# A change to a kernel

A Trainium2 kernel in raw Bass. Each change is traced through the code before it is run; then its result is given, and at the end why.

## The inputs

From the reference program:

~~~python
kernel_name = 'mk_seq_preln_d1_jaxref_r8_7d34bc'
_drawn_inputs = setup_inputs
def setup_inputs(seed: int=0):
    np.random.seed(seed)
    _w = jnp.asarray
    def _L0_attn_setup():
        import jax, jax.numpy as jnp
        import numpy as np
        key = jax.random.key(seed)
        k1, k2, k3 = jax.random.split(key, 3)
        N, S, D = (8, 256, 128)
        x = jax.random.normal(k1, (N, S, D), dtype=jnp.float32)
        std = np.sqrt(2.0 / D).astype(np.float32)
        w_lhs = jax.random.normal(k2, (1, 1, D), dtype=jnp.float32) * std
        w_rhs = jax.random.normal(k3, (1, 1, D), dtype=jnp.float32) * std
        return {'x': x, 'w_lhs': w_lhs, 'w_rhs': w_rhs}
    _L0_attn_in = _L0_attn_setup()
    def _L0_ffn_setup():
        import math
        import jax, jax.numpy as jnp
        import numpy as np
        TOP_K = 2
        _GELU_C = math.sqrt(2.0 / math.pi)
        def gelu_new(x):
            return 0.5 * x * (1.0 + jnp.tanh(_GELU_C * (x + 0.044715 * x * x * x)))
        key = jax.random.key(seed)
        ks = jax.random.split(key, 6)
        B, T, C, E, H = (2, 256, 128, 8, 512)
        s_in = 1.0 / math.sqrt(C)
        s_hid = 1.0 / math.sqrt(H)
        return {'x': jax.random.normal(ks[0], (B, T, C), dtype=jnp.float32), 'router_w': jax.random.normal(ks[1], (E, C), dtype=jnp.float32) * s_in, 'w_fc': jax.random.normal(ks[2], (E, C, H), dtype=jnp.float32) * s_in, 'b_fc': jax.random.normal(ks[3], (E, H), dtype=jnp.float32) * 0.02, 'w_proj': jax.random.normal(ks[4], (E, H, C), dtype=jnp.float32) * s_hid, 'b_proj': jax.random.normal(ks[5], (E, C), dtype=jnp.float32) * 0.02}
    _L0_ffn_in = _L0_ffn_setup()
    _d = {'L0_attn_x': _L0_attn_in['x'], 'L0_attn_w_lhs': _L0_attn_in['w_lhs'], 'L0_attn_w_rhs': _L0_attn_in['w_rhs'], 'L0_ffn_router_w': _L0_ffn_in['router_w'], 'L0_ffn_w_fc': _L0_ffn_in['w_fc'], 'L0_ffn_b_fc': _L0_ffn_in['b_fc'], 'L0_ffn_w_proj': _L0_ffn_in['w_proj'], 'L0_ffn_b_proj': _L0_ffn_in['b_proj']}
    _x0 = _d['L0_attn_x']
    _d['L0_attn_x'] = jax.random.normal(jax.random.fold_in(jax.random.key(seed), 1), (4, 1024, 128), dtype=_x0.dtype)
    del _x0
    return _d
def setup_inputs(seed=0):
    import zlib
    import numpy as np
    out = dict(_drawn_inputs(seed))
    spreads = {}
    factors = {'L0_ffn_b_fc': 6.116, 'L0_ffn_b_proj': 4.093}
    for name, (base, spread) in spreads.items():
        noise = np.random.default_rng([zlib.crc32(name.encode()), seed]).standard_normal(out[name].shape)
        drawn = base * np.exp(spread * noise) if base else spread * noise
        out[name] = jnp.asarray(drawn.astype(out[name].dtype))
    for name, factor in factors.items():
        out[name] = (out[name] * factor).astype(out[name].dtype)
    return out
~~~

## The kernel

This version passes the check below. Parts that the changes do not touch are left out, as marked.

~~~python
import math
from contextlib import ExitStack
import concourse.bass as bass
from concourse import mybir
P = 128
F32 = mybir.dt.float32
F32R = mybir.dt.float32r
F16 = mybir.dt.float16
U32 = mybir.dt.uint32
I32 = mybir.dt.int32
ALU = mybir.AluOpType
ACT = mybir.ActivationFunctionType
AX_X = mybir.AxisListType.X
# ... lines 14 to 19 stand in the diff
    E = router_wT.shape[1]
    HID = w_fc.shape[2]
    HC = HID // P
    B = 4
    BT = NT // B
    S = BT * P
    N = NT * P
    K = 2
    ROW = D + 2
    H = 2
    W = H * P
    NB = 8
    NTILES = -(-((K * N + E * (W - 1)) // W) // NB) * NB
    assert (K * 2 * S - E * (W - 1)) // W >= NB and (K * 3 * S - E * (W - 1)) // W >= 2 * NB
    GROUPS = [slice(0, NB), slice(NB, 2 * NB), slice(2 * NB, NTILES)]
# ... lines 35 to 37 left out
    SPARE = K * N + E * W
    results = nc.dram_tensor("results", [SPARE + NTILES * W, D], F32, kind="Internal").ap()
    assert D == P and NT % (B * 8) == 0 and E == 8
    with ExitStack() as ctx:
        def sb(name, shape, dt):
            return ctx.enter_context(nc.sbuf_tensor(name, shape, dt))
        def sem(name):
            return ctx.enter_context(nc.semaphore(name))
        TU = BT // 2
# ... lines 47 to 65 left out
        ones_r = sb("ones_r", [P, P], F32R)
        inv_sum = sb("inv_sum", [P, 2, TU], F32)
# ... lines 68 to 73 stand in the diff
        neg_mean = sb("neg_mean", [P, 2, TU], F32)
        rstd = sb("rstd", [P, 2, TU], F32)
# ... lines 76 to 89 left out
        wfc_hi = sb("wfc_hi", [P, E, HID], F16)
        wfc_lo = sb("wfc_lo", [P, E, HID], F16)
# ... lines 92 to 115 left out
        taken = sb("taken", [P, BT + 1, E], F16)
        rank = sb("rank", [P, BT, E], F32)
        slot_f = sb("slot_f", [P, BT, K], F32)
        slot = sb("slot", [P, NT, K], I32)
        next_slot = sb("next_slot", [P, E], F32)
        row_id = sb("row_id", [P, NT, K], F32)
        before = sb("before", [P, P], F16)
        ones16 = sb("ones16", [P, P], F16)
        stage = sb("stage", [P, 2, BT, K, ROW], F32)
# ... lines 125 to 131 stand in the diff
        tile_id = sb("tile_id", [P, NTILES], F32)
        past = sb("past", [P, NTILES, E], F32)
# ... lines 134 to 145 left out
        turn_experts = sb("turn_experts", [P, NTILES // NB], I32)
        tile_start = sb("tile_start", [P, NTILES], I32)
# ... lines 148 to 153 left out
        xT = h_all[:, 0:NH * W].bitcast(F16).rearrange("p (a n) -> p a n", a=NH)
        biased = h_all[:, NH * W:2 * NH * W].rearrange("p (a h d) -> p a h d", a=NH, h=H)
# ... lines 156 to 158 left out
        result_row = [sb(f"result_row{a}", [P, H], I32) for a in range(NR)]
# ... lines 160 to 162 left out
        av_ps = ctx.enter_context(nc.psum_tensor("av_ps", [P, 2, 512], F32))
        att = av_ps[:, :, :].rearrange("p a (t c) -> p (a t) c", t=2)
        def rank_at(b):
            return bank[1][:, 0:(BT + 1) * E] if b + 1 < B else av_ps[:, 1, 256:256 + (BT + 1) * E]
# ... lines 167 to 170 left out
        w_in = sem("w_in")
        wfc_in = sem("wfc_in")
# ... lines 173 to 178 stand in the diff
        spread_made = sem("spread_made")
        mean_turned = sem("mean_turned")
# ... lines 181 to 224 left out
        ranks_made = sem("ranks_made")
        ranks_kept = sem("ranks_kept")
# ... lines 227 to 231 left out
        dve_chain = sem("dve_chain")
# ... lines 233 to 238 left out
        table_made = sem("table_made")
# ... lines 240 to 297 left out
        def make_table(eng, link, settle, group, parts=(0, 1)):
            of = GROUPS[group]
            last_group = group + 1 == len(GROUPS)
            n = of.stop - of.start
            k_, e_, row, last = tile_id[:, of], of_expert[:, of], tile_row[:, of], tile_last[:, of]
            if 0 in parts:
# ... lines 304 to 326 stand in the diff
                link(eng.tensor_scalar(last_row[:, :], count[:, :], float(-W), 0.0, ALU.add, ALU.max))
                yield
                settle()
                for i in range(3):
                    w = 1 << i
                    eng.tensor_copy(ends[i + 1][:, 0:w], ends[i][:, 0:w])
                    link(eng.tensor_tensor(ends[i + 1][:, w:E], ends[i][:, w:E], ends[i][:, 0:E - w], ALU.add))
                    yield
                    settle()
                link(eng.tensor_tensor(first[:, :], ends[3][:, :], ends[0][:, :], ALU.subtract))
                yield
                settle()
            if 1 in parts:
                link(eng.tensor_tensor(past[:, of, :], per(k_, n), over(ends[3][:, :], n), ALU.is_ge))
                yield
                settle()
                if group == 0:
                    link(eng.tensor_scalar(offset[:, :], first[:, :], float(-W), None, ALU.mult))
                    yield
                    settle()
                else:
                    link(eng.tensor_tensor(offset[:, :], used[:, :], first[:, :], ALU.subtract))
                    yield
                    settle()
                    link(eng.tensor_scalar(offset[:, :], offset[:, :], float(W), None, ALU.mult))
                    yield
                    settle()
                link(eng.tensor_reduce(e_, past[:, of, :], AX_X, ALU.add))
                yield
                settle()
                link(eng.tensor_scalar(e_, e_, float(E - 1), None, ALU.min))
# ... lines 358 to 362 left out
                link(eng.tensor_tensor(expert_row[:, of, :], past[:, of, :], over(offset[:, :], n), ALU.mult))
                yield
                settle()
                link(eng.tensor_tensor(past[:, of, :], past[:, of, :], over(last_row[:, :], n), ALU.mult))
                yield
                settle()
                link(eng.tensor_reduce(row, expert_row[:, of, :], AX_X, ALU.add))
                yield
                settle()
                link(eng.tensor_reduce(last, past[:, of, :], AX_X, ALU.add))
                yield
                settle()
                link(eng.scalar_tensor_tensor(out=row, in0=k_, scalar=float(W), in1=row, op0=ALU.mult, op1=ALU.add))
# ... lines 376 to 380 left out
                link(eng.tensor_tensor(skipped[:, of], row, last, ALU.subtract))
                yield
                settle()
                link(eng.tensor_scalar(row, k_, ends[3][:, E - 1:E], float(W), ALU.is_ge, ALU.mult))
                yield
                settle()
                link(eng.tensor_tensor(skipped[:, of], skipped[:, of], row, ALU.add))
# ... lines 388 to 393 left out
                link(eng.tensor_tensor(spare_row[:, of, :], spare_row[:, of, :], spare[:, of, :], ALU.mult))
                yield
                settle()
                link(eng.scalar_tensor_tensor(out=row, in0=e_, scalar=float(N), in1=last, op0=ALU.mult, op1=ALU.add))
# ... lines 398 to 400 left out
                link(eng.tensor_tensor(digits[:, turns, :], e_.rearrange("p (i a) -> p i a", a=NB),
                                       digit[:, :].unsqueeze(1).to_broadcast([P, n // NB, NB]), ALU.mult))
                yield
                settle()
                link(eng.tensor_reduce(turn_number[:, turns], digits[:, turns, :], AX_X, ALU.add))
# ... lines 406 to 410 left out
                if not last_group:
                    link(eng.tensor_scalar(offset[:, :], first[:, :], float(NB), None, ALU.min))
                    yield
                    settle()
                    link(eng.tensor_scalar(taken_now[:, :], ends[3][:, :], float(NB), None, ALU.min))
                    yield
                    settle()
                    if group == 0:
                        link(eng.tensor_tensor(used[:, :], taken_now[:, :], offset[:, :], ALU.subtract))
                    else:
                        link(eng.tensor_tensor(taken_now[:, :], taken_now[:, :], offset[:, :], ALU.subtract))
                        yield
                        settle()
                        link(eng.tensor_tensor(used[:, :], used[:, :], taken_now[:, :], ALU.add))
                    yield
                    settle()
                eng.tensor_copy(tile_start[:, of], row).then_inc(table_made, 1)
# ... lines 428 to 430 left out
        def later(i, least=1):
            return not isinstance(i, int) or i >= least
# ... lines 433 to 462 left out
        DIGIT = E.bit_length() - 1
        def no_experts(first):
            pass
        def expert_loader(engine, of):
            def load_digits(turn):
                return engine.value_load(turn_experts[0:1, bass.ds(turn, 1)], min_val=0, max_val=E ** NB - 1)
            def load_experts(first):
                if isinstance(first, int) and first == NTILES:
# ... lines 471 to 473 left out
                if isinstance(first, int) and first == 0:
# ... lines 475 to 480 left out
        def up_ps(a, c):
            return sc_ps[:, 2 * (a % 2) + c // 2, (c % 2) * W:(c % 2 + 1) * W]
# ... lines 483 to 491 left out
        def _(sp):
# ... lines 493 to 506 left out
            sp.wait_ge(table_made, 1)
            def more_dispatched(group):
                sp.wait_ge(dispatched[group - 1], 16 * K * 2 * BT)
                sp.wait_ge(table_made, group + 1)
            def load(k, a):
                start = sp.value_load(tile_start[0:1, bass.ds(k, 1)], min_val=0, max_val=E * N - W)
                if later(k, NB):
                    if isinstance(k, int) and k < NB + 3:
                        sp.wait_ge(stepped, turned_at(k - NB))
                    sp.wait_ge(row_made, k - NB + 2)
                sp.dma_start(xs[a], slots[bass.ds(start, W), :].rearrange("(p h) r -> p h r", h=H)).then_inc(xs_in[a], 16)
# ... lines 518 to 529 left out
        def _(pool):
# ... lines 531 to 545 left out
            for a in range(NB):
                ins = pool.memset(digit[:, a:a + 1], float(E ** a))
# ... lines 548 to 550 left out
            pool.iota(spare[:, :, :], pattern=[[W, NTILES], [1, H]], base=SPARE, channel_multiplier=H,
# ... lines 552 to 563 left out
            def scale(u):
# ... lines 565 to 567 left out
                pool.tensor_scalar(neg_mean[:, u % 2, :], moments[:, u % 2, :, 0], -1.0, 1.0, ALU.mult, ALU.mult).then_inc(mean_turned, 1)
# ... lines 569 to 575 left out
                pool.tensor_tensor(shift[:, u % 2, :], neg_mean[:, u % 2, :], rstd[:, u % 2, :], ALU.mult).then_inc(shift_made, 1)
            def scale_ln2(u):
                mine = rstd2[:, (u // 2) % 2, (u % 2) * TU:(u % 2 + 1) * TU]
                pool.wait_ge(ln2_moments, u + 1)
                pool.tensor_scalar(neg_mean2[:, u % 2, :], moments2[:, u % 2, :, 0], -1.0, 1.0, ALU.mult, ALU.mult).then_inc(ln2_mean, 1)
# ... lines 581 to 588 left out
                pool.tensor_tensor(shift2[:, u % 2, :], neg_mean2[:, u % 2, :], mine, ALU.mult).then_inc(ln2_shift, 1)
            def low_part(i):
                raw, hi, lo = piece(i)
                pool.wait_ge(w_scaled, i + 1)
                pool.tensor_tensor(lo, raw, hi, ALU.subtract).then_inc(w_split, 1)
            EMPTY_PIECES = -(-E * H * ROW // HID)
            def clear_empty():
# ... lines 596 to 598 left out
                pool.iota(empty[:, :, :, D], pattern=[[W, E], [1, H]], base=K * N, channel_multiplier=H,
                          allow_small_or_imprecise_dtypes=True).then_inc(empty_made, 1)
            def store_empty(half):
                pool.wait_ge(empty_made, 2)
                first = slots.rearrange("(e n) r -> e n r", e=E)[:, 0:W, :].rearrange("e (p h) r -> p e (h r)", h=H)
                of = slice(half * E // 2, (half + 1) * E // 2)
                pool.dma_start(first[:, of, :], empty[:, of, :, :].rearrange("p e h r -> p e (h r)")).then_inc(emptied, 16)
            def dispatch(b, i):
                t, k = divmod(i, K)
                n = b * BT + t
                pool.wait_ge(h2lo_made, n + 1)
                pool.wait_ge(meta_made, b + 1)
                if n == 0:
                    pool.wait_ge(emptied, 32)
                pool.indirect_dma_start(out=slots[:, :], out_offset=bass.IndirectOffsetOnAxis(ap=slot[:, n, k:k + 1], axis=0),
                                        in_=stage[:, b % 2, t, k, :], in_offset=None).then_inc(dispatched[b % 2], 16)
            def gate_powers(b):
                pool.wait_ge(gap_made, b + 1)
                if b >= 1:
                    pool.wait_ge(slots_made, 4 * b)
                pool.tensor_tensor(gate2[:, :], euler[:, :], gap[:, :], ALU.pow).then_inc(gate_exp, 1)
# ... lines 620 to 622 left out
            SCATTERS = K * BT
            assert len(PACE_OWN) + len(PACE_MAX) + len(PACE_NEXT) == SCATTERS
            def dispatch_own(b, part):
                for i, n in enumerate(PACE_OWN):
# ... lines 627 to 629 left out
                    dispatch(b, i)
            def dispatch_max(b):
                for i, n in enumerate(PACE_MAX):
                    pool.wait_ge(max_made, maxed_at(b + 2, n))
                    dispatch(b, len(PACE_OWN) + i)
            def dispatch_next(b, part):
                for i, n in enumerate(PACE_NEXT):
                    if i // 4 == part:
                        pool.wait_ge(exp_made, exp_at(b + 2, n))
                        dispatch(b, len(PACE_OWN) + len(PACE_MAX) + i)
            for u in range(4):
                scale(u)
            for b in range(B):
# ... lines 643 to 645 left out
                if b >= 2:
                    dispatch_max(b - 2)
                    dispatch_next(b - 2, 0)
                if b >= 1:
                    scale_ln2(2 * b - 1)
                if b == 1:
                    for i in range(3, EMPTY_PIECES):
                        low_part(i)
# ... lines 654 to 671 stand in the diff
                if b + 2 < B:
                    scale(2 * b + 4)
                    scale(2 * b + 5)
# ... lines 675 to 687 stand in the diff
                pool.wait_ge(row_made, k + 1)
                pool.wait_ge(gated_made, k + 1)
# ... lines 690 to 692 left out
            def step(k, a):
                for i in LAST_SCATTERS.get(k, ()):
                    dispatch(B - 1, i)
# ... lines 696 to 701 left out
        def _(act):
# ... lines 703 to 731 left out
            def make_h2(u, t):
                act.wait_ge(ln2_shift, u + 1)
                b = u // 2
                n = token_tile(u, t)
                if u >= 1:
                    act.wait_ge(h2lo_made, n - TU + 1)
                if b >= 2:
                    act.wait_ge(dispatched[b % 2], 16 * K * BT * (b // 2))
                scale = rstd2[:, b % 2, (u % 2) * TU + t:(u % 2) * TU + t + 1]
                bias = shift2[:, u % 2, t:t + 1]
                act.activation(h2[:, t, :], res[:, n, :], ACT.Identity, bias=bias, scale=scale).then_inc(h2_made, 1)
                high = stage[:, b % 2, (u % 2) * TU + t, :, :].bitcast(F16)[:, :, 0:D]
                act.activation(high, res[:, n, :].unsqueeze(1).to_broadcast([P, K, D]), ACT.Identity,
                               bias=bias, scale=scale).then_inc(h2hi_made, 1)
            def split_weights(i):
                raw, hi, lo = piece(i)
                if i == 0:
                    act.wait_ge(scales_made, 1)
                act.activation(hi, raw, ACT.Copy, scale=scale_up[:, 0:1])
                act.activation(raw, raw, ACT.Copy, scale=scale_up[:, 0:1]).then_inc(w_scaled, 1)
# ... lines 752 to 759 left out
            for b in range(B):
                if b == 1:
                    split_weights(0)
                    split_weights(1)
                keep_again(b, 0)
                if b == 1:
                    split_weights(2)
                keep_again(b, 1)
                if b >= 1:
                    make_h2(2 * b - 2, 0)
                    make_h2(2 * b - 2, 1)
                keep_again(b, 2)
                if b >= 1:
                    make_h2(2 * b - 2, 2)
                keep_again(b, 3)
                keep_rows(2 * b)
                for n in range(BT):
                    exponent(b, n)
                    if n == 0 and b >= 1:
                        make_h2(2 * b - 2, 3)
                    if n in (1, 2, 3, 4) and b + 1 < B:
                        u, t = divmod(2 * (n - 1), TU)
                        normalise(2 * b + 2 + u, t)
# ... lines 783 to 790 stand in the diff
                keep_rows(2 * b + 1)
                for n in range(BT, EXPS):
                    if n == BT + 2 and b + 1 < B:
                        high_parts(2 * b + 2)
# ... lines 795 to 802 stand in the diff
                if isinstance(k, int) and k < 2:
                    act.wait_ge(first_turned, k + 1)
                else:
                    act.wait_ge(stepped, turned_at(k))
                act.activation(xT[:, a % NH, :], bank[a % 2][:, :].bitcast(F16)[:, 0:2 * W], ACT.Copy).then_inc(xT_made, 1)
# ... lines 808 to 815 left out
                ins.then_inc(gelu_done, 1)
            def step(k, a):
                if tile_there(k + 2):
# ... lines 819 to 834 stand in the diff
                o = bank[u % 2 if u < 2 else 0]
                for t in range(TU):
# ... lines 837 to 844 left out
            def score(b, n):
# ... lines 846 to 850 left out
                pe.matmul(o, q_hi[:, a, rows], hT_hi[:, a, cols], start=True, stop=False, skip_group_check=True)
                pe.matmul(o, q_hi[:, a, rows], hT_lo[:, a, cols], start=False, stop=False, skip_group_check=True)
                mm = pe.matmul(o, q_lo[:, a, rows], hT_hi[:, a, cols], start=False, stop=True, skip_group_check=True)
# ... lines 854 to 860 left out
            def shift_scores(n):
                pe.matmul(exp_source(n), ones_r[:, :], neg_rows[:, :], start=False, stop=True, skip_group_check=True).then_inc(shifted, 1)
            def spread_rows():
                pe.matmul(bank[1][:, :], ones_r[:, :], neg_rows[:, :], start=True, stop=True, skip_group_check=True).then_inc(rows_spread, 1)
            def attend(b, n):
                m = EXPS * b + n
                pe.wait_ge(exp_made, m + 1)
                for t in range(TU):
                    mm = pe.matmul(att[:, t, 0:AUG], probT[:, m % RING, t * P:(t + 1) * P], h_aug[:, b % 2, exp_rows(n), :],
                                   start=(n % BT == 0 and t % 2 == 0), stop=(n % BT == BT - 1), skip_group_check=True)
                if m % GROUP == GROUP - 1:
                    mm.then_inc(av_done, 1)
            def route(b):
                pe.wait_ge(rwlo_made, 1)
                for t in range(BT):
                    rows = slice(t * P, (t + 1) * P)
# ... lines 877 to 882 stand in the diff
                pe.wait_ge(taken_made, b + 1)
                pe.matmul(rank_ps[:, :], before[:, :], taken[:, :, :].rearrange("p t e -> p (t e)"), start=True, stop=False,
                          skip_group_check=True)
                for t in range(BT):
                    later_tiles = rank_ps[:, (t + 1) * E:(BT + 1) * E].rearrange("p (t e) -> p t e", e=E)
                    mm = pe.matmul(later_tiles, ones16[:, :], taken[:, t:t + 1, :].to_broadcast([P, BT - t, E]), start=False,
                                   stop=(t == BT - 1), skip_group_check=True)
# ... lines 890 to 895 stand in the diff
                else:
                    pe.wait_ge(exp_made, exp_at(b - 1, 8))
# ... lines 898 to 900 left out
                else:
                    attend(b - 1, 12)
                    parts_made(2 * b + 1)
                    route(b)
                    attend(b - 1, 13)
# ... lines 906 to 916 left out
                if b >= 1:
                    attend(b - 1, 14)
                pe.wait_ge(again_kept, TU * b + 1)
                score(b, 5)
                if b >= 1:
                    pe.wait_ge(exp_made, exp_at(b - 1, 11))
# ... lines 923 to 934 stand in the diff
                pe.wait_ge(rows_made, 2 * b + 1)
                shift_scores(0)
# ... lines 937 to 945 left out
                attend(b, 0)
                pe.wait_ge(max_made, maxed_at(b, 9))
                shift_scores(3)
                attend(b, 1)
# ... lines 950 to 954 left out
                attend(b, 2)
                pe.wait_ge(max_made, maxed_at(b, 11))
                shift_scores(5)
                attend(b, 3)
# ... lines 959 to 963 left out
                attend(b, 4)
# ... lines 965 to 971 left out
                attend(b, 5)
                attend(b, 6)
                pe.wait_ge(exp_made, exp_at(b, 7))
                turn_negs(2 * b + 1)
                attend(b, 7)
                pe.wait_ge(rows_made, 2 * b + 2)
                shift_scores(8)
                if b >= 1:
                    pe.wait_ge(ranks_kept, b)
# ... lines 981 to 985 left out
                shift_scores(11)
                pe.wait_ge(res_made, 2 * b + 1)
# ... lines 988 to 997 stand in the diff
            expert = {}
            def turn_slots(k, a):
# ... lines 1000 to 1002 left out
                o = bank[a % 2][:, :].bitcast(F16)
                for part in range(2):
                    for h in range(H):
                        x = xs[a][:, h, :].bitcast(F16)[:, part * D:(part + 1) * D]
                        mm = pe.transpose(o[:, part * W + h * P:part * W + (h + 1) * P], x, ident16[:, :])
                if isinstance(k, int) and k < 2:
                    mm.then_inc(first_turned, 1)
            def up(k, a):
# ... lines 1011 to 1014 left out
                for c in range(HC):
                    o = up_ps(a, c)
                    w = slice(c * P, (c + 1) * P)
                    pe.matmul(o, wfc_hi[:, e, w], xT[:, a % NH, 0:W], start=True, stop=False, skip_group_check=True)
                    pe.matmul(o, wfc_hi[:, e, w], xT[:, a % NH, W:2 * W], start=False, stop=False, skip_group_check=True)
                    mm = pe.matmul(o, wfc_lo[:, e, w], xT[:, a % NH, 0:W], start=False, stop=True, skip_group_check=True)
                mm.then_inc(stepped, 1)
            def down(k, a, of, last):
                e = of
                pe.wait_ge(gelu_done, k + 1)
                if isinstance(k, int) and k == 1:
                    pe.wait_ge(ranks_kept, B)
                if later(k, 2):
                    pe.wait_ge(biased_made, k - 1)
                for h in range(H):
                    s = slice(h * P, (h + 1) * P)
                    o = av_ps[:, a % 2, h * D:(h + 1) * D]
                    for c in range(HC):
                        mm = pe.matmul(o, hid[:, a % NH, c, s], wpr[:, e, c, :], start=(c == 0 and h == 0), stop=(c == HC - 1), skip_group_check=True)
                if last:
                    mm.then_inc(stepped, 1)
            def step(k, a):
# ... lines 1037 to 1040 left out
                if isinstance(k, int) and k == 2:
# ... lines 1042 to 1046 left out
            pe.wait_ge(table_made, 1)
            turn_slots(0, 0)
            turn_slots(1, 1)
            run_tiles(pe, expert_loader(pe, expert), step, 2, 1, lambda group: pe.wait_ge(table_made, group + 1))
        @block.vector
        def _(dve):
            def take_stats(u):
                if u < 2:
                    dve.wait_ge((x0_in, x_in[0])[u], 16)
                else:
                    dve.wait_ge(x_in[u // 2], 16)
                for t in range(TU):
                    ins = dve.bn_stats(stats[:, u % 2, t, :], res[:, token_tile(u, t), :])
                ins.then_inc(stats_made, 1)
                dve.wait_ge(stats_made, u + 1)
                if u >= 2:
                    dve.wait_ge(mean_turned, u - 1)
                for t in range(TU):
                    ins = dve.bn_aggr(moments[:, u % 2, t, :], stats[:, u % 2, t, :])
                ins.then_inc(moments_made, 1)
                dve.wait_ge(moments_made, u + 1)
                if u >= 4:
                    dve.wait_ge(rstd_made, u - 3)
                dve.tensor_scalar(var_eps[:, u % 4, :], moments[:, u % 2, :, 1], EPS, None, ALU.add).then_inc(var_made, 1)
            def take_spread(u):
# ... lines 1072 to 1074 left out
                dve.tensor_tensor(spread[:, (u // 2) % 2, at], var_eps[:, u % 4, :], rstd[:, u % 2, :], ALU.mult).then_inc(spread_made, 1)
            def low_parts(u):
# ... lines 1077 to 1081 left out
                dve.tensor_tensor(hT_lo[:, b % 2, cols], src, hT_hi[:, b % 2, cols].bitcast(F32), ALU.subtract).then_inc(hTlo_made, 1)
                dve.scalar_tensor_tensor(out=q_lo[:, b % 2, cols], in0=src, scalar=w_d[:, 2:3], in1=q_hi[:, b % 2, cols].bitcast(F32),
                                         op0=ALU.mult, op1=ALU.subtract).then_inc(qlo_made, 1)
            def keep_hrw(b):
                dve.wait_ge(hrw_made, b + 1)
                o = bank[0][:, 0:2 * BT * E].rearrange("p (t j e) -> p t e j", j=2, e=E)
                dve.tensor_reduce(h_aug[:, b % 2, :, D + 1:AUG], o, AX_X, ALU.add).then_inc(hrw_kept, 1)
# ... lines 1089 to 1092 left out
                dve.tensor_tensor(x_logits[:, b % 2, :, :], h_aug[:, b % 2, :, D + 1:AUG], bc(spread[:, b % 2, :], BT), ALU.mult).then_inc(xlogits_made, 1)
            chain = [0]
            def link(ins):
                chain[0] += 1
                ins.then_inc(dve_chain, 1)
                dve.wait_ge(dve_chain, chain[0])
# ... lines 1099 to 1106 left out
            def find_scales():
# ... lines 1108 to 1111 left out
                link(dve.tensor_scalar(scale_up[:, :], scale_up[:, :], TOP, None, ALU.mult))
                dve.sem_inc(scales_made, 1)
                link(dve.tensor_scalar(scale_down[:, :], pow2[:, :], 1.0 / TOP, None, ALU.mult))
# ... lines 1115 to 1121 left out
            def shift_again(b, r):
                dve.wait_ge(rows_spread, b + 1)
                dve.wait_ge(again_kept, TU * b + r + 1)
                dve.tensor_tensor(again[:, r, :], again[:, r, :], bank[1][:, :], ALU.add).then_inc(again_shifted, 1)
            def join_max(u):
# ... lines 1127 to 1134 left out
                dve.tensor_tensor(neg_cols[:, :, 1], neg_max[:, half, :], neg_cols[:, :, 0], ALU.subtract).then_inc(negs_made, 1)
            def bc(ap, n=BT):
                return ap.unsqueeze(2).to_broadcast([P, n, E])
            def add_attention(u):
# ... lines 1139 to 1142 left out
                for t in range(TU):
                    n = token_tile(u, t)
                    ins = dve.scalar_tensor_tensor(out=res[:, n, :], in0=att[:, t, 0:D], scalar=inv_sum[:, half, t:t + 1],
                                                   in1=res[:, n, :], op0=ALU.mult, op1=ALU.add)
                ins.then_inc(res_made, 1)
                dve.tensor_tensor(lg_part[:, :, :], att[:, :, D + 1:AUG], bc(inv_sum[:, half, :], TU), ALU.mult).then_inc(lgpart_made, 1)
            def add_logits(u):
                b, half = divmod(u, 2)
                dve.wait_ge(lgpart_made, u + 1)
                dve.wait_ge(xlogits_made, b + 1)
                at = slice(half * TU, (half + 1) * TU)
                dve.tensor_tensor(lg[:, at, :], lg_part[:, :, :], x_logits[:, b % 2, at, :], ALU.add).then_inc(lg_made, 1)
            def take_stats2(u):
                dve.wait_ge(res_made, u + 1)
                for t in range(TU):
                    ins = dve.bn_stats(stats2[:, u % 2, t, :], res[:, token_tile(u, t), :])
                ins.then_inc(ln2_stats, 1)
            def take_moments2(u):
                dve.wait_ge(ln2_stats, u + 1)
                if u >= 2:
                    dve.wait_ge(ln2_mean, u - 1)
                for t in range(TU):
                    ins = dve.bn_aggr(moments2[:, u % 2, t, :], stats2[:, u % 2, t, :])
                ins.then_inc(ln2_moments, 1)
                dve.wait_ge(ln2_moments, u + 1)
                if u >= 2:
                    dve.wait_ge(ln2_rstd, u - 1)
                dve.tensor_scalar(var2[:, u % 2, :], moments2[:, u % 2, :, 1], EPS, None, ALU.add).then_inc(ln2_var, 1)
            def split_h2(u, t):
                n = token_tile(u, t)
                b = u // 2
                dve.wait_ge(h2_made, n + 1)
                dve.wait_ge(h2hi_made, n + 1)
                part = stage[:, b % 2, (u % 2) * TU + t, :, :].bitcast(F16)
                dve.tensor_tensor(part[:, :, D:2 * D], h2[:, t, :].unsqueeze(1).to_broadcast([P, K, D]), part[:, :, 0:D], ALU.subtract).then_inc(h2lo_made, 1)
# ... lines 1178 to 1186 left out
            def settle():
                dve.wait_ge(dve_chain, chain[0])
            def picks(b):
                dve.wait_ge(lg_made, 2 * b + 2)
                if b >= 1:
                    dve.wait_ge(ranked, b)
                for k in range(K):
                    p = pick[k]
                    route_settle()
                    route_link(dve.tensor_reduce(best[:, :, k], lg[:, :, :], AX_X, ALU.max))
                    yield
                    route_settle()
                    route_link(dve.tensor_tensor(p[:, :, :], lg[:, :, :], bc(best[:, :, k]), ALU.is_equal))
                    yield
                    route_settle()
                    route_link(dve.scalar_tensor_tensor(out=p[:, :, :], in0=p[:, :, :], scalar=-2.0 * E, in1=expert_id[:, :, :],
                                                        op0=ALU.mult, op1=ALU.add))
                    yield
                    route_settle()
                    route_link(dve.tensor_reduce(first_id[:, :], p[:, :, :], AX_X, ALU.min))
                    yield
                    route_settle()
                    route_link(dve.tensor_tensor(p[:, :, :], p[:, :, :], bc(first_id[:, :]), ALU.is_equal))
                    yield
                    if k == 0:
                        route_settle()
                        route_link(dve.scalar_tensor_tensor(out=lg[:, :, :], in0=p[:, :, :], scalar=-3e38, in1=lg[:, :, :],
                                                            op0=ALU.mult, op1=ALU.add))
                        yield
                route_settle()
                dve.tensor_tensor(taken[:, 0:BT, :], pick[0][:, :, :], pick[1][:, :, :], ALU.add).then_inc(taken_made, 1)
            def find_gap(b):
                route_link(dve.tensor_tensor(first_id[:, :], best[:, :, 1], best[:, :, 0], ALU.subtract))
# ... lines 1220 to 1223 left out
                dve.tensor_tensor(gap[:, :], first_id[:, :], rstd2[:, b % 2, :], ALU.mult).then_inc(gap_made, 1)
            def keep_ranks(b):
                rank_ps = rank_at(b)
                dve.wait_ge(ranked, b + 1)
                dve.tensor_tensor(rank[:, :, :], rank_ps[:, 0:BT * E].rearrange("p (t e) -> p t e", e=E),
                                  next_slot[:, :].unsqueeze(1).to_broadcast([P, BT, E]), ALU.add).then_inc(ranks_made, 1)
                dve.wait_ge(ranks_made, b + 1)
                dve.tensor_tensor(next_slot[:, :], next_slot[:, :], rank_ps[:, BT * E:(BT + 1) * E], ALU.add).then_inc(ranks_kept, 1)
            def find_slots(b):
                at = slice(b * BT, (b + 1) * BT)
                for k in range(K):
                    route_link(dve.tensor_tensor(pick[k][:, :, :], pick[k][:, :, :], rank[:, :, :], ALU.mult))
                route_settle()
                for k in range(K):
                    ins = dve.tensor_reduce(slot_f[:, :, k], pick[k][:, :, :], AX_X, ALU.add)
# ... lines 1239 to 1242 left out
                route_link(dve.tensor_scalar(gate_sum[:, :], gate2[:, :], 1.0, None, ALU.add))
# ... lines 1244 to 1246 left out
                dve.tensor_tensor(gates[:, :, 1], gates[:, :, 0], gate2[:, :], ALU.mult).then_inc(slots_made, 1)
                dve.wait_ge(slots_made, 4 * b + 4)
                if b >= 2:
                    dve.wait_ge(dispatched[b % 2], 16 * K * BT * (b // 2))
# ... lines 1251 to 1257 stand in the diff
            dve.wait_ge(rwhi_made, 1)
            dve.tensor_tensor(rw_lo, rwT[:, :], rw_hi.bitcast(F32), ALU.subtract).then_inc(rwlo_made, 1)
# ... lines 1260 to 1264 left out
            for b in range(B):
                for n in range(8):
                    row_max(b, n)
                    if b >= 1 and n == 0:
                        add_logits(2 * b - 2)
# ... lines 1270 to 1285 stand in the diff
                    add_logits(2 * b - 1)
                    choose = picks(b - 1)
# ... lines 1288 to 1303 stand in the diff
                    find_peaks(3)
                row_max(b, 12)
                if b >= 1:
                    for _ in range(4):
                        next(choose)
                else:
                    find_peaks(4)
                    find_peaks(5)
                row_max(b, 13)
# ... lines 1313 to 1334 stand in the diff
                    take_spread(2 * b + 2)
                    take_spread(2 * b + 3)
                if b >= 1:
                    for t in range(TU):
                        split_h2(2 * b - 1, t)
# ... lines 1340 to 1353 stand in the diff
                    take_stats(2 * b + 4)
                if b + 1 < B:
# ... lines 1356 to 1381 stand in the diff
            def keep_rows(k, a):
                dve.wait_ge(xs_in[a], 16 * (k // NB + 1))
# ... lines 1384 to 1389 left out
            def add_bias(k, a, of):
                e = of
                dve.wait_ge(stepped, down_at(k))
                o = av_ps[:, a % 2, 0:H * D].rearrange("p (h d) -> p h d", h=H)
                y = biased[:, a % NH, :, :]
                dve.tensor_tensor(y, o, bpr[:, bass.ds(e, 1), :].to_broadcast([P, H, D]), ALU.add).then_inc(biased_made, 1)
            def gate(k, a):
# ... lines 1397 to 1399 left out
                for h in range(H):
                    ins = dve.tensor_scalar(gated[k % NR][h], biased[:, a % NH, h, :], row_gate[:, a, h:h + 1], None, ALU.mult)
                ins.then_inc(gated_made, 1)
# ... lines 1403 to 1413 stand in the diff
                        next(late_table, None)
                if k == 11:
                    for _ in late_table:
                        pass
# ... lines 1418 to 1422 left out
            run_each_tile(expert_loader(dve, expert), step, 3, lambda group: dve.wait_ge(table_made, group + 1))
            for b in range(B):
# ... lines 1425 to 1428 left out
                dve.tensor_tensor(r, r, both[:, :, 0, :], ALU.add).then_inc(summed, 1)
                dve.wait_ge(summed, b + 1)
                dve.tensor_tensor(r, r, both[:, :, 1, :], ALU.add).then_inc(added, 1)
_INS = ['L0_attn_x', 'L0_attn_w_lhs', 'L0_attn_w_rhs', 'L0_ffn_router_w', 'L0_ffn_w_fc', 'L0_ffn_b_fc',
        'L0_ffn_w_proj', 'L0_ffn_b_proj']
def kernel(**inputs):
# ... lines 1435 to 1440 left out
    n_e, _, hid = w_fc.shape
# ... lines 1442 to 1462 left out
~~~

## The check

Each version is built for the chip and then run in the instruction-level simulator with its race detector on. The run must end, and the outputs must be finite and agree with the reference within bounds. A version can fail by a data race, a semaphore race, a deadlock, NaN or inf, wrong values, a read of memory that it has not written, or a refusal by the build. The simulator fills memory that was never written with NaN and refuses most reads of bytes that still belong to an earlier tile. The race detector takes semaphore waits and drains, with what follows from them, as order. Queue order serves between TensorE's matmuls and transposes, except in the row-tile case below; on another engine it does not order a compute instruction's write after an earlier compute instruction's read, whatever the distance. It also counts as data races, when nothing orders them, two engines on one PSUM bank and 32-partition quadrant, reads included; two matmuls from different row tiles of one tiling mode into one bank and quadrant; and two Pool instructions in which different Q7 cores both read or both write the same 16 partitions, the cores being counted from each operand's start partition. A wait on an engine's compute instruction covers its earlier compute instructions. Most reads of SBUF or PSUM bytes last written under another tensor's name are refused, padding included.

## Change 1, to the kernel above

~~~diff
--- before.py
+++ after.py
@@ -14,6 +14,7 @@
 RMAX = bass.bass_isa.ReduceOp.max
 EPS = 1e-5
 TOP = 2.0 ** 14
+TO_WHOLE = 1.5 * 2.0 ** 23
 def preln_attention_moe(nc, x, w_lhs, w_rhs, router_wT, w_fc, b_fc, w_proj, b_proj, out):
     NT = x.shape[1]
     D = x.shape[2]
@@ -68,6 +69,7 @@
         w_d = sb("w_d", [P, 3], F32)
         ident = sb("ident", [P, P], F32)
         ident16 = sb("ident16", [P, P], F16)
+        busy = sb("busy", [P, 512], F16)
         stats = sb("stats", [P, 2, TU, 6], F32)
         moments = sb("moments", [P, 2, TU, 2], F32)
         var_eps = sb("var_eps", [P, 4, TU], F32)
@@ -125,7 +127,6 @@
         empty = raw_fc[:, 0:E * H * ROW].rearrange("p (e h r) -> p e h r", e=E, h=H)
         region = sb("region", [P, E], F32)
         count = sb("count", [P, E], F32)
-        tiles_i = sb("tiles_i", [P, E], I32)
         tiles = sb("tiles", [P, E], F32)
         ends = [sb(f"ends{i}", [P, E], F32) for i in range(4)]
         last_row = sb("last_row", [P, E], F32)
@@ -173,6 +174,7 @@
         wpr_in = sem("wpr_in")
         piece_peaks = sem("piece_peaks")
         consts = sem("consts")
+        busy_made = sem("busy_made")
         stats_made = sem("stats_made")
         moments_made = sem("moments_made")
         var_made = sem("var_made")
@@ -304,23 +306,21 @@
                 link(eng.tensor_tensor(count[:, :], next_slot[:, :], region[:, :], ALU.subtract))
                 yield
                 settle()
-                link(eng.tensor_scalar(tiles[:, :], count[:, :], float(W - 1) if last_group else 0.0, None, ALU.add))
-                yield
-                settle()
-                link(eng.tensor_copy(tiles_i[:, :], tiles[:, :]))
-                yield
-                settle()
-                link(eng.tensor_scalar(tiles_i[:, :], tiles_i[:, :], W.bit_length() - 1, None, ALU.logical_shift_right))
-                yield
-                settle()
-                link(eng.tensor_copy(tiles[:, :], tiles_i[:, :]))
+                link(eng.tensor_scalar(tiles[:, :], count[:, :], float(W - 1) / 2 if last_group else -float(W - 1) / 2, 1.0 / W,
+                                       ALU.add, ALU.mult))
+                yield
+                settle()
+                link(eng.tensor_scalar(tiles[:, :], tiles[:, :], TO_WHOLE, None, ALU.add))
                 yield
                 settle()
                 if group == 0:
-                    link(eng.tensor_copy(ends[0][:, :], tiles[:, :]))
+                    link(eng.tensor_scalar(ends[0][:, :], tiles[:, :], TO_WHOLE, None, ALU.subtract))
                     yield
                     settle()
                 else:
+                    link(eng.tensor_scalar(tiles[:, :], tiles[:, :], TO_WHOLE, None, ALU.subtract))
+                    yield
+                    settle()
                     link(eng.tensor_tensor(ends[0][:, :], tiles[:, :], used[:, :], ALU.subtract))
                     yield
                     settle()
@@ -654,18 +654,15 @@
                     clear_empty()
                     for half in range(2):
                         store_empty(half)
-                if b == 2:
+                if b >= 2:
+                    dispatch_next(b - 2, 1)
+                if b >= 1:
+                    gate_powers(b - 1)
+                if b == B - 1:
                     for i in range(EMPTY_PIECES, PIECES):
                         low_part(i)
-                if b >= 2:
-                    dispatch_next(b - 2, 1)
-                if b >= 1:
-                    gate_powers(b - 1)
                 if b >= 1 and b + 1 < B:
                     dispatch_own(b - 1, 0)
-                if b == B - 1:
-                    for i in range(2):
-                        dispatch(b - 1, i)
                 if b == 0:
                     pool.wait_ge(peak_made, 1)
                     pool.partition_all_reduce(peaks[:, :], peak[:, :], P, RMAX).then_inc(peaks_made, 1)
@@ -675,13 +672,13 @@
                 scale_ln2(2 * b)
                 if b >= 1 and b + 1 < B:
                     dispatch_own(b - 1, 1)
-            for i in range(2, 11):
+            for i in range(7):
                 dispatch(B - 2, i)
             scale_ln2(2 * B - 1)
-            for i in range(11, 13):
+            for i in range(7, 10):
                 dispatch(B - 2, i)
             gate_powers(B - 1)
-            for i in range(13, SCATTERS):
+            for i in range(10, SCATTERS):
                 dispatch(B - 2, i)
             LAST_SCATTERS = {3: range(0, 4), 4: range(4, 7), 5: range(7, 10), 6: range(10, 13), 7: range(13, SCATTERS)}
             def give_back(k, a):
@@ -783,8 +780,8 @@
                         normalise(2 * b + 2 + u, t + 1)
                     if n in (3, 5) and b == 1:
                         split_weights((n + 3) // 2)
-                    if n in (3, 4, 5) and b == 2:
-                        split_weights(2 + n)
+                    if n in (1, 2, 3) and b == B - 1:
+                        split_weights(4 + n)
                     if n >= BT - 2 and b >= 1:
                         for t in (0, 1) if n == BT - 2 else (2, 3):
                             make_h2(2 * b - 1, t)
@@ -795,8 +792,6 @@
                     if n == BT + 5 and b + 1 < B:
                         high_parts(2 * b + 3)
                     exponent(b, n)
-            for t in range(TU):
-                make_h2(2 * B - 2, t)
             act.wait_ge(small_in, 32)
             expert = {}
             def copy_xT(k, a):
@@ -819,16 +814,23 @@
                     copy_xT(k + 2, (a + 2) % NB)
                 if tile_there(k):
                     gelu(k, a)
-                if isinstance(k, int) and k < 2:
-                    for t in (0, 1) if k == 0 else (2, 3):
-                        make_h2(2 * B - 1, t)
+                if isinstance(k, int) and k < 5:
+                    make_h2(*((2 * B - 2, 3), (2 * B - 1, 0), (2 * B - 1, 1), (2 * B - 1, 2), (2 * B - 1, 3))[k])
             act.activation(gelu_ready[:, :], scale_down[:, 0:1], ACT.Gelu_apprx_tanh)
             act.wait_ge(table_made, 1)
+            make_h2(2 * B - 2, 0)
+            make_h2(2 * B - 2, 1)
             copy_xT(0, 0)
             copy_xT(1, 1)
+            make_h2(2 * B - 2, 2)
             run_tiles(act, expert_loader(act, expert), step, 0, 1, lambda group: act.wait_ge(table_made, group + 1))
         @block.tensor
         def _(pe):
+            def stay_busy(n):
+                for _ in range(n):
+                    pe.matmul(av_ps[:, 1, :], busy[:, 0:P], busy[:, :], start=True, stop=True, skip_group_check=True)
+            pe.wait_ge(busy_made, 1)
+            stay_busy(20)
             pe.wait_ge(consts, N_CONSTS)
             def turn_h(u):
                 b = u // 2
@@ -877,6 +879,8 @@
                     o = bank[0][:, 2 * t * E:2 * (t + 1) * E]
                     pe.matmul(o, hT_hi[:, b % 2, rows], rw_parts[:, :], start=True, stop=False, skip_group_check=True)
                     mm = pe.matmul(o[:, 0:E], hT_lo[:, b % 2, rows], rw_hi, start=False, stop=True, skip_group_check=True)
+                    if b == 0 and t + 1 < BT:
+                        stay_busy(1)
                 mm.then_inc(hrw_made, 1)
             def rank_batch(b):
                 rank_ps = rank_at(b)
@@ -890,6 +894,7 @@
                 mm.then_inc(ranked, 1)
             turn_h(0)
             turn_h(1)
+            stay_busy(10)
             for b in range(B):
                 if b == 0:
                     parts_made(0)
@@ -923,12 +928,12 @@
                 score(b, 6)
                 pe.wait_ge(again_kept, TU * b + 2)
                 score(b, 7)
+                if b >= 1:
+                    attend(b - 1, 15)
                 pe.wait_ge(again_kept, TU * b + 3)
                 if b == 0:
                     route(0)
                     pe.wait_ge(hrw_kept, 1)
-                else:
-                    attend(b - 1, 15)
                 turn_negs(2 * b)
                 pe.wait_ge(again_kept, TU * b + 4)
                 score(b, 8)
@@ -988,10 +993,10 @@
                 pe.wait_ge(lgpart_made, 2 * b + 1)
                 attend(b, 8)
                 attend(b, 9)
+                attend(b, 10)
                 if b + 1 < B:
                     parts_made(2 * b + 2)
                     turn_h(2 * b + 3)
-                attend(b, 10)
                 attend(b, 11)
             for n in range(12, EXPS):
                 attend(B - 1, n)
@@ -1251,7 +1256,8 @@
                 dve.tensor_copy(stage[:, b % 2, :, :, D], row_id[:, at, :])
                 dve.tensor_copy(stage[:, b % 2, :, :, D + 1], gates[:, :, :]).then_inc(meta_made, 1)
             first_table = make_table(dve, note, settle, 0)
-            for u in range(4):
+            dve.memset(busy[:, :], 1.0).then_inc(busy_made, 1)
+            for u in range(2):
                 take_stats(u)
             dve.wait_ge(w_in, 32)
             dve.tensor_tensor(w_d[:, 2:3], w_d[:, 0:1], w_d[:, 1:2], ALU.mult).then_inc(w_made, 1)
@@ -1270,16 +1276,18 @@
                         take_stats2(2 * b - 2)
                     if b >= 1 and n == 1:
                         take_moments2(2 * b - 2)
+                    if b == B - 1 and 2 <= n < 6:
+                        for _ in range((5, 5, 6, 20)[n - 2]):
+                            next(first_table, None)
                     if b >= 1 and n >= 6:
                         split_h2(2 * b - 2, n - 6)
                 if b == 0:
                     keep_hrw(0)
                 join_max(2 * b)
-                if b >= 1:
-                    split_h2(2 * b - 2, 2)
+                if b == 0:
+                    take_stats(2)
                 row_max(b, 8)
                 if b >= 1:
-                    split_h2(2 * b - 2, 3)
                     add_attention(2 * b - 1)
                 row_max(b, 9)
                 if b >= 1:
@@ -1288,16 +1296,19 @@
                     next(choose)
                     next(choose)
                 else:
+                    take_stats(3)
                     find_peaks(0)
                 row_max(b, 10)
                 if b >= 1:
                     take_stats2(2 * b - 1)
+                    split_h2(2 * b - 2, 2)
                 else:
                     find_peaks(1)
                     find_peaks(2)
                 row_max(b, 11)
                 if b >= 1:
                     take_moments2(2 * b - 1)
+                    split_h2(2 * b - 2, 3)
                     next(choose)
                     next(choose)
                 else:
@@ -1313,22 +1324,18 @@
                 if b >= 1:
                     for _ in choose:
                         pass
-                    if b == B - 1:
-                        for _ in range(4):
-                            next(first_table)
                 else:
                     find_peaks(6)
                 row_max(b, 14)
                 if b == 0:
                     find_peaks(7)
-                if b == B - 1:
-                    for _ in range(8):
-                        next(first_table)
                 row_max(b, 15)
                 join_max(2 * b + 1)
                 if b >= 1:
                     find_gap(b - 1)
                     keep_ranks(b - 1)
+                if b == 2:
+                    next(first_table)
                 if b == 0:
                     join_peaks()
                 if b + 1 < B:
@@ -1340,14 +1347,24 @@
                 add_attention(2 * b)
                 for r in (0, 1):
                     shift_again(b, r)
+                if b == 2:
+                    for _ in range(2):
+                        next(first_table)
                 if b + 1 < B:
                     low_parts(2 * b + 2)
                 for r in (2, 3):
                     shift_again(b, r)
+                if b == 2:
+                    for _ in range(3):
+                        next(first_table)
                 if b + 1 < B:
                     low_parts(2 * b + 3)
                 if b == 0:
                     find_scales()
+                if b == B - 1:
+                    add_logits(2 * b)
+                    take_stats2(2 * b)
+                    take_moments2(2 * b)
                 if b >= 1:
                     find_slots(b - 1)
                 if b + 2 < B:
@@ -1356,26 +1373,18 @@
                     keep_hrw(b + 1)
                 if b + 2 < B:
                     take_stats(2 * b + 5)
-                if b == B - 1:
-                    add_logits(2 * b)
-                    take_stats2(2 * b)
-                    take_moments2(2 * b)
-                if b == B - 1:
-                    for _ in first_table:
-                        pass
+            dve.wait_ge(table_made, 1)
             second_table = make_table(dve, note, settle, 1)
-            for t in range(TU):
-                split_h2(2 * B - 2, t)
-                for _ in range(2):
-                    next(second_table)
-            for _ in range(6):
+            for _ in range(8):
                 next(second_table)
             add_attention(2 * B - 1)
             add_logits(2 * B - 1)
+            for _ in picks(B - 1):
+                pass
             take_stats2(2 * B - 1)
             take_moments2(2 * B - 1)
-            for _ in picks(B - 1):
-                pass
+            for t in range(3):
+                split_h2(2 * B - 2, t)
             find_gap(B - 1)
             late_table = make_table(dve, note, settle, 2)
             expert = {}
@@ -1403,11 +1412,12 @@
             def step(k, a):
                 if k == 2:
                     keep_ranks(B - 1)
+                    split_h2(2 * B - 2, 3)
                     find_slots(B - 1)
-                    for t in range(TU):
-                        split_h2(2 * B - 1, t)
+                if 2 <= k < 6:
+                    split_h2(2 * B - 1, k - 2)
                 if 3 <= k < 6:
-                    for _ in range(9):
+                    for _ in range(12):
                         next(second_table, None)
                 if 6 <= k < 11:
                     for _ in range(8):
~~~

### Trace

1. Hunks in order.
- `TO_WHOLE`, SBUF `busy` [P,512] F16 and semaphore `busy_made` are added; `tiles_i` is removed.
- `make_table`: float rounding of `tiles` replaces the integer shift; `tiles`, `ends[0]`.
- Pool: `low_part(EMPTY_PIECES..)` moves from b=2 to b=3, after `gate_powers`; two early `dispatch(2,i)` join the tail; `w_scaled`, `h2lo_made`, `meta_made`.
- ACT: `split_weights(5..7)` move to b=3, n=1..3; `make_h2(6,*)` and `make_h2(7,*)` spread around `table_made` and steps 0..4; `h2`, `stage`.
- PE: `stay_busy` writes `av_ps[:,1,:]`; `attend(b-1,15)` and `attend(b,10)` move earlier.
- DVE: memset of `busy`; `take_stats(2)`, `(3)` later; `first_table` stepped in b=2 and b=3; `split_h2` moved; tail reordered; new `wait_ge(table_made, 1)`.

2. Sizes. NT=32, BT=8, TU=4, W=256, ROW=130, HID=512, SCATTERS=16, EMPTY_PIECES=ceil(2080/512)=5. `busy` adds 1024 bytes per partition; the total cannot be formed from the printed lines.

3. Rounding. Floor form: (c-127.5)/256 lies within 0.498 of floor(c/256): c=255 gives 0.498, c=256 gives 0.502, c=0 gives -0.498. Adding 1.5·2^23 rounds at unit spacing, giving 0, 1, 0. Ceiling form: c=0 gives 0.498→0, c=1 gives 0.502→1, c=256 gives 1.498→1. No ties arise, and both match the shift. Every instruction is followed by `yield` and `settle()`.

4. `stay_busy`. F16 operands, 512 fp32 columns, exactly one bank. `busy` is written by the memset and read after `pe.wait_ge(busy_made, 1)`. Does it spoil an accumulation? `att` tiles 2 and 3 and `rank_at(3)` live in that bank. All calls come before `attend(0,0)`, whose t=2 matmul has `start=True`; `rank_at(3)` opens with `start=True`. The calls inside `route(0)` sit between groups in `bank[0]`, another bank. The first DVE read of the bank is `add_attention(0)`, after later matmuls, and the Trainium skill (PSUM — Partial Sum Buffer) states that matmuls complete in program order. This closes.

5. What does `first_table` read? Its first instruction reads `next_slot`. It now issues in b=2 directly after `keep_ranks(b - 1)`, so it counts batches 0 and 1. Before, it ran in b=3 ahead of `keep_ranks(2)`: the same two batches. The assert on `K * 2 * S` agrees with two batches.

6. Is that read ordered after the write? `keep_ranks(1)` ends with
`dve.tensor_tensor(next_slot[:, :], next_slot[:, :], rank_ps[:, BT * E:(BT + 1) * E], ALU.add).then_inc(ranks_kept, 1)`.
Its only waits, `ranked` and `ranks_made`, come before this write. The loop then runs `if b == 2: next(first_table)`. This is the generator's first step: slicing, `if 0 in parts:`, then `link(eng.tensor_tensor(count[:, :], next_slot[:, :], region[:, :], ALU.subtract))`. The hunk begins at the first line of that branch, so no `settle()` precedes it. `link` here is `note`, whose body is left out; it receives an instruction already emitted. The two DVE instructions are adjacent with no wait on `ranks_kept` ≥ 2 between them. The Trainium skill (VectorE: DVE Perf Modes) warns that the drain after a DVE op does not make a same-engine read-after-write safe, and that stale reads were measured between consecutive ops. Between compute instructions the check accepts queue order only on TensorE. Previously, most of a batch lay between, with waits such as `dve.wait_ge(slots_made, 4 * b + 4)` in `find_slots(1)`, which cover the earlier write. This read has lost that cover: an unordered write and read of `next_slot` in SBUF, on every schedule, in b=2.

7. Step counts for `first_table`. Part 0 of group 0 yields at count, scale, add, subtract, `last_row`, three prefix steps and `first`: 9 yields. The bare `next` calls in b=2 number 1+2+3=6, so none exhausts it. In b=3 a further 5+5+6+20=36 calls with a default finish it. The write of `next_slot` in `keep_ranks(2)` follows many `settle()` waits, so the `count` read is covered. `second_table` gets 8 bare calls against 10 yields in part 0, then 36 with a default. Its first read of `next_slot` follows `keep_ranks(2)` with the `slots_made` wait of `find_slots(2)` in between, which closes that side.

8. Can the b=3 weight split deadlock? ACT runs `split_weights(5,6,7)` at n=1,2,3 in increasing order, bringing `w_scaled` to 8. Pool's `low_part(5..7)` waits for 6..8 after `gate_powers(2)`, which needs `find_gap(2)` late in b=3, long after n=3. No cycle there. The raw pieces 5..7 begin past the five pieces that `empty` overlays; `piece` itself is left out. PE's wait on `w_split` is left out too.

9. `h2` handoff inside the loop. `make_h2(2b-1,t)` waits `h2lo_made` ≥ n-TU+1, that is `split_h2(2b-2,t)`. For t=2,3 these now follow `row_max(b,10)` and `row_max(b,11)`, while ACT waits at n=7, after `exponent(b,6)`. On PE, `max_made` for 11 is awaited before `shift_scores(5)`, so row 11 is scored before ACT reaches n=7; the exact score lines are left out. `take_stats2(2b-1)` and `take_moments2(2b-1)` precede the respective splits. No cycle shows.

10. Tail. ACT makes (6,0), (6,1), two `copy_xT`, then (6,2). These need `ln2_shift` ≥ 7 from `scale_ln2(6)`, fed by `take_moments2(6)` in b=3, and `dispatched[1]` ≥ 256 from batch 1. DVE waits for them after `take_moments2(7)`; (6,2) sits behind `first_turned` ≥ 2, which needs PE past `attend(3,15)` and the slot loads. Whether PE's tail needs `find_gap(3)` is not printed. ACT step 0 makes (6,3); DVE splits it at k=2. ACT step 1 makes (7,0), needing split (6,0), done, and `ln2_shift` ≥ 8 after Pool's 7 dispatches of batch 2, whose `meta_made` ≥ 3 comes from `find_slots(2)`. Step 4 makes (7,3), split at DVE k=5. Pool's `LAST_SCATTERS` at k=7 dispatches t=7 and needs `h2lo_made` 32, from DVE k=5; k=3 needs 26, from DVE k=3. `give_back` at earlier k needs earlier `row_made` and `gated_made`. `down(1)` waits `ranks_kept` 4 from DVE k=2, whose `keep_ranks` comes first. The printed waits form no cycle. `h2lo_made` still rises in token order.

11. PE moves. `attend(b-1,15)` now precedes the `again_kept` wait and keeps its own `exp_made` wait; `attend(b,10)` precedes `turn_h`, likewise self-guarded. Both write only `av_ps`, still in order n. `take_stats(2)` and `(3)` keep their `mean_turned` waits, and Pool's `scale(2)`, `scale(3)` simply block longer; ACT's `normalise(2,·)` at n=1 of b=0 comes after `join_max(0)`, next to `take_stats(2)`.

12. Weighing. The one fault certain from the printed lines is step 6: `count` reads `next_slot` immediately after `keep_ranks(1)` writes it, without a semaphore wait. It is met in b=2, before the reordered tail, where a hidden deadlock is possible but unshown. An SBUF overflow from `busy` would come earlier, yet nothing printed indicates it. The forecast is a reported data race on `next_slot`.

Verdict before the run: it fails with a data race (chance of passing: 10 in 100).

### Result

The version failed with a data race.

~~~text
RaceCondition: Single-core race (core 0)
READ(next_slot) without proper synchronization with prior op WRITE(next_slot) which is DVE instruction #305, but this READ is only synchronized with DVE instructions through #304.
Prior Instruction I-7557 : DVE TensorTensor wait:S[ranks_made]>=2 out=[dt.float32@next_slot_set:[[8, 128], [1, 8]]] in=[dt.float32@next_slot_set:[[8, 128], [1, 8]], dt.float32@bank1_set+64:[[512, 128], [1, 8]]] op=AluOpType.add  update:S[ranks_kept]++1
Current Instruction I-7558 : DVE TensorTensor out=[dt.float32@count_set:[[8, 128], [1, 8]]] in=[dt.float32@next_slot_set:[[8, 128], [1, 8]], dt.float32@region_set:[[8, 128], [1, 8]]] op=AluOpType.subtract  update:S[dve_chain]++1
~~~

## Trying a fix

Step 6 found this: I-7557, DVE #305, is the closing write of `keep_ranks(1)`, and I-7558 is the `count` read, ordered only through #304. A wait for `ranks_kept` ≥ 2 must precede the moved `next(first_table)`; step 7 already covers the `second_table` read.

~~~diff
--- before.py
+++ after.py
@@ -1336,4 +1336,5 @@
                     keep_ranks(b - 1)
                 if b == 2:
+                    dve.wait_ge(ranks_kept, b)
                     next(first_table)
                 if b == 0:
~~~

At b=2 `keep_ranks(0)` and `keep_ranks(1)` have raised `ranks_kept` to 2, so the wait for `b` covers the write of `next_slot`. Both increments come from earlier instructions of the same engine, so it cannot deadlock, and it takes no space. Later steps start with `settle()`, which also covers this read before `keep_ranks(2)` writes. The remaining risk is a second fault in the reordered tail, where some waits are left out. Chance of passing: 80 in 100.

The patched version passed the check.

The run confirms that the wait orders the `count` read after the write of `next_slot`, and that no second fault shows in the simulator; the patched version was not run on a chip. The patch cures the race and keeps the first step in `b == 2`. It gives up only back-to-back issue of those two DVE instructions. The same wait could stand at the end of `keep_ranks`, where it would also bind the other batches.

## Why change 1 failed

The rule comes from the check: between compute instructions, queue order counts only for TensorE's matmuls and transposes (the row-tile case apart), so a DVE read after a DVE write needs a semaphore wait or drain. In the kernel before the change the first step of `first_table` ran in `b == 3`, after `dve.wait_ge(slots_made, 4 * b + 4)` in `find_slots(1)`; a wait on an engine's compute instruction covers its earlier compute instructions.

A chip is exposed too: a stale `next_slot` would lack batch 1's rows, so `count` and the tile table would be wrong (not run).

The trace in hindsight. The forecast was right, and step 6 decided it. Step 9 is loose where it puts ACT's wait "at n=7, after `exponent(b,6)`": the loop calls `exponent(b, n)` before `make_h2`, so the wait also follows `exponent(b,7)`. Step 10 says that the `h2lo_made` count of 26, needed by Pool's k=3 scatters, comes from DVE k=3; the count stands at 24 after batches 0 to 2, and the loop `for t in range(3): split_h2(2 * B - 2, t)` brings it to 27 before the steps begin. Step 4 puts the bank's first DVE read at `add_attention(0)`; this leans on left-out lines. Steps 8 to 10 also rest partly on left-out lines, and step 6 did not see the body of `note`. The patched version differs by one wait, so in the simulator it settles the doubts about SBUF space for `busy`, a tail deadlock and the moved weight split. The trace named no second fault.

To carry over. When a change moves a generator's first `next()` or any DVE block to a new place, look back for the DVE instructions that last wrote what the moved block reads. Between each such write and the read must stand a drain or a semaphore wait that covers the write; a wait on a later compute instruction of the same engine covers it too.
